# A change to a kernel

A Trainium2 kernel in raw Bass for eight cores. Each change is traced through the code before it is run; then its result is given, and at the end why.

## The inputs

From the reference program:

~~~python
kernel_name = 'mk_seq_preln_d1_jaxref_4096_05d227'
def setup_inputs(seed: int = 0):
    np.random.seed(seed)
    _w = jnp.asarray
    def _L0_attn_setup():
        import jax, jax.numpy as jnp
        import numpy as np
        DIM = 4096
        N_HEADS = 32
        HEAD_DIM = DIM // N_HEADS
        key = jax.random.key(seed)
        k0, k1, k2, k3, k4 = jax.random.split(key, 5)
        B, T = (2, 2048)
        x = jax.random.normal(k0, (B, T, DIM), dtype=jnp.float32)
        s = 1.0 / np.sqrt(DIM)
        wq = jax.random.normal(k1, (DIM, DIM), dtype=jnp.float32) * s
        wk = jax.random.normal(k2, (DIM, HEAD_DIM), dtype=jnp.float32) * s
        wv = jax.random.normal(k3, (DIM, HEAD_DIM), dtype=jnp.float32) * s
        wo = jax.random.normal(k4, (DIM, DIM), dtype=jnp.float32) * s
        return {'x': x, 'wq': wq, 'wk': wk, 'wv': wv, 'wo': wo}
    _L0_attn_in = _L0_attn_setup()
    def _L0_ffn_setup():
        import jax, jax.numpy as jnp
        import numpy as np
        B, S, D, O, E, R = (2, 4096, 4096, 4096, 8, 16)
        TOP_K = 2
        SCALING = 32.0 / 16.0
        key = jax.random.key(seed)
        k = jax.random.split(key, 6)
        x = jax.random.normal(k[0], (B, S, D), dtype=jnp.float32)
        W_base = jax.random.normal(k[1], (O, D), dtype=jnp.float32) * 0.02
        b_base = jax.random.normal(k[2], (O,), dtype=jnp.float32) * 0.02
        W_router = jax.random.normal(k[3], (E, D), dtype=jnp.float32) * 0.01
        lora_A = jax.random.normal(k[4], (E, R, D), dtype=jnp.float32) * (1.0 / np.sqrt(D))
        lora_B = jax.random.normal(k[5], (E, O, R), dtype=jnp.float32) * 0.02
        return {'x': x, 'W_base': W_base, 'b_base': b_base, 'W_router': W_router, 'lora_A': lora_A, 'lora_B': lora_B}
    _L0_ffn_in = _L0_ffn_setup()
    _d = {
        "L0_attn_x": _L0_attn_in["x"],
        "L0_attn_wq": _L0_attn_in["wq"],
        "L0_attn_wk": _L0_attn_in["wk"],
        "L0_attn_wv": _L0_attn_in["wv"],
        "L0_attn_wo": _L0_attn_in["wo"],
        "L0_ffn_W_base": _L0_ffn_in["W_base"],
        "L0_ffn_b_base": _L0_ffn_in["b_base"],
        "L0_ffn_W_router": _L0_ffn_in["W_router"],
        "L0_ffn_lora_A": _L0_ffn_in["lora_A"],
        "L0_ffn_lora_B": _L0_ffn_in["lora_B"],
    }
    _x0 = _d["L0_attn_x"]
    _d["L0_attn_x"] = jax.random.normal(jax.random.fold_in(jax.random.key(seed), 1), (1, 8192, 4096), dtype=_x0.dtype)
    del _x0
    return _d
~~~

## The kernel

This version passes the check below. Parts that the changes do not touch are left out, as marked.

~~~python
import contextlib
import numpy as np
import ml_dtypes
import concourse.bass as bass
import concourse.mybir as mybir
from concourse.bass_utils import run_bass_kernel_spmd
from concourse.alu_op_type import AluOpType as OP
F32 = mybir.dt.float32
BF16 = mybir.dt.bfloat16
AF = mybir.ActivationFunctionType
bf = ml_dtypes.bfloat16
D = 4096
# ... lines 13 to 15 left out
NEARLY = 8
NENT = 64
SCALE = 1.0 / float(np.sqrt(128.0))
# ... lines 19 to 26 left out
         + [(s, tt) for half in (LOW, HIGH) for s in (6, 7) for tt in half]
         + [(s, tt) for half in (LOW, HIGH) for s in (8, 9, 10) for tt in half]
         + [(s, tt) for s in range(11, 16) for tt in range(8)])
UNIT_OF = {u: n for n, u in enumerate(UNITS)}
FINAL_UNIT = [max(n for n, u in enumerate(UNITS) if u[0] == s) for s in range(16)]
QUARTER_UNIT = [UNIT_OF[(7, 3)] - 1 + (10 * k) // 16 for k in range(16)] + [
    UNIT_OF[(8, 0)] + (3 * k) // 4 for k in range(16)]
QUARTERS_AT = {n: [k for k in range(32) if QUARTER_UNIT[k] == n] for n in QUARTER_UNIT}
ROUTER_AT = {QUARTER_UNIT[4 * tt + 3] + 1: tt for tt in range(8)}
EXPERT_AT = {QUARTER_UNIT[4 * tt + 3] + 2: tt for tt in range(8)}
def n_batches(e):
    return e // 2 + 1
FIRST_BATCH = [sum(n_batches(x) for x in range(e)) for e in range(NENT + 1)]
NBATCH = FIRST_BATCH[NENT]
# ... lines 41 to 46 stand in the diff
        p -= NU
    return AT_POS.get(p)
def sums_of(e):
    n, first = (e + 1) // 4, FIRST_BATCH[e]
    parts = max(1, (n + 3) // 4)
    out = []
    for i in range(parts):
        size = n // parts + (i < n % parts)
        rest = (e + 1) % 4 if i == parts - 1 else 0
        out.append((e, first, size, rest >= 2, rest % 2 == 1))
        first += 2 * size
    return out
SUMS = [x for e in range(NENT) for x in sums_of(e)]
SUMS_BY = [sum(1 for x in SUMS if x[0] < e) for e in range(NENT + 1)]
def last_batch(k):
    e, first, size, pair, single = SUMS[k]
    return first + 2 * size + pair + single - 1
STEPS = [(k, i) for k in range(len(SUMS)) for i in range(1, max(SUMS[k][2], 1) + 1)]
def is_end(n):
    k, i = STEPS[n]
    return i == max(SUMS[k][2], 1)
END_STEP = {STEPS[n][0]: n for n in range(len(STEPS)) if is_end(n)}
STEP_OF = {}
for n, (k, i) in enumerate(STEPS):
    first = SUMS[k][1]
    reads = range(first + 2 * i if i > 1 else first, first + 2 * i + 2)
    for b in (range(first, last_batch(k) + 1) if is_end(n) else reads):
        STEP_OF.setdefault(b, n)
def sum_ticks():
    add, den, inv = [], [], []
    for n, (k, i) in enumerate(STEPS):
        e, first = SUMS[k][0], SUMS[k][1]
        if not is_end(n):
            add.append(first + 2 * i + 1)
            continue
        a = max(last_batch(k), den[SUMS[k - NRED][0]] if k >= NRED else 0)
        add.append(a)
        if k == SUMS_BY[e + 1] - 1:
            d = max(a + (6 if e >= 12 else 4), den[-1] + 1 if e else 0)
            den.append(d)
            inv.append((d, d + 1) if e >= 12 else (d, d))
    for b in range(NBATCH):
        old = before_in_slot(b)
        assert old is None or add[STEP_OF[old]] < b
    assert add == sorted(add)
    return add, den, inv
NRED = 4
ADD_TICK, DEN_TICK, INV_TICK = sum_ticks()
# ... lines 95 to 101 stand in the diff
        if b + 1 == FIRST_BATCH[e + 1]:
            copy.append(max(pv[b] - (e >= 12), INV_TICK[e - 1][1] if e else 0))
    assert all(pv[b] <= b + NU - 1 for b in range(NBATCH))
    return pv, copy
PV_TICK, COPY_TICK = weighted_ticks()
LAST_TICK = max(PV_TICK[-1], INV_TICK[-1][1], COPY_TICK[-1])
NBUF = 3
def buffer_uses():
    uses = []
    for tick in range(LAST_TICK + 1):
        if tick < NBATCH:
            uses.append(("scores", tick))
        uses += [("den", e) for e in range(NENT - 1) if DEN_TICK[e] == tick]
    buf = {u: n % NBUF for n, u in enumerate(uses)}
    before = {u: uses[n - NBUF] for n, u in enumerate(uses) if n >= NBUF}
    buf["den", NENT - 1] = 2
    before["den", NENT - 1] = [u for u in uses if buf[u] == 2][-1]
# ... lines 119 to 129 left out
def late_tick(tick):
    return NEARLY + (tick - WINDOW_0) // WINDOW, (tick - WINDOW_0) % WINDOW
HALVES = [(0, 0), (1, 0), (0, 1), (1, 1)] + [(ot, hh) for ot in range(2, 32) for hh in range(2)]
LAST_HALF = {ot: i for i, (ot, hh) in enumerate(HALVES)}
EARLY_QUARTER = {2 + (29 * j) // 16: j for j in range(4 * NEARLY)}
# ... lines 135 to 144 left out
        assert {u for u in at[:8 * k + 8] if u is not None} == set(range(8 * k + i + 1))
    return at
def build_nc():
    nc = bass.Bass("TRN2", target_bir_lowering=False)
    xown = nc.dram_tensor("xown", [1024, D], F32, kind="ExternalInput").ap()
    xt = nc.dram_tensor("xt", [NGROUP, 128, NCHUNK * 512], F32, kind="ExternalInput").ap()
    wqh = nc.dram_tensor("wqh", [32, 128, D], F32, kind="ExternalInput").ap()
    wkvh = nc.dram_tensor("wkvh", [128, NCHUNK * 256], F32, kind="ExternalInput").ap()
    woh = nc.dram_tensor("woh", [8, 128, NCHUNK * 512], F32, kind="ExternalInput").ap()
    wbh = nc.dram_tensor("wbh", [8, 128, NCHUNK * 512], F32, kind="ExternalInput").ap()
    bbase = nc.dram_tensor("bbase", [1, D], F32, kind="ExternalInput").ap()
    wra_in = nc.dram_tensor("wra", [128, NCHUNK * 136], F32, kind="ExternalInput").ap()
    bflat = nc.dram_tensor("bflat", [128, D], F32, kind="ExternalInput").ap()
# ... lines 158 to 163 stand in the diff
    held = contextlib.ExitStack()
    def left(stack, name, shape, dtype):
        return stack.enter_context(nc.sbuf_tensor(name, shape, dtype, side="left"))
    def right(stack, name, shape, dtype):
        return stack.enter_context(nc.sbuf_tensor(name, shape, dtype, side="right"))
    with held:
        ident = left(held, "identsb", [128, 128], BF16)
        masks = left(held, "masks", [128, 1024], BF16)
        accs = masks[:].bitcast(F32)
        diagneg, padneg = masks[:, 0:512], masks[:, 512:1024]
        ones = left(held, "ones", [128, 128], BF16)
        eps_t = left(held, "epst", [128, 1], F32)
        shift = left(held, "shift", [128, 1], F32)
        negS = left(held, "negS", [128, 2], F32)
        stats = left(held, "stats", [128, 48], F32)
        mvo = left(held, "mvo", [128, 16], F32)
        negmuo = left(held, "negmuo", [128, 8], F32)
        lnvo = left(held, "lnvo", [128, 8], F32)
        rstdo = left(held, "rstdo", [128, 8], F32)
        negmuro = left(held, "negmuro", [128, 8], F32)
        xnT = left(held, "xnT", [128, NCHUNK * 1024], BF16)
        KV = left(held, "KV", [128, 16384], BF16)
        qr = left(held, "qr", [128, 9 * 4096], BF16)
        pk = contextlib.ExitStack()
        kwork = right(pk, "kwork", [128, 5120], BF16)
        tsum = kwork[:, 0:2048]
        sqf, accx = kwork[:, 0:1024].bitcast(F32), kwork[:, 1024:2048].bitcast(F32)
# ... lines 191 to 196 stand in the diff
        xe1 = right(p2, "xe1", [128, 4096], BF16)
        p2.close()
        p3 = contextlib.ExitStack()
        uring = right(p3, "uring", [128, NU * 1024], BF16)
        red = [right(p3, f"red{i}", [128, 512], BF16) for i in range(NRED)]
        sinv = right(p3, "sinv", [128, 512], F32)
        praw = right(p3, "praw", [128, 512], F32)
        inv16 = right(p3, "inv16", [128, 16], F32)
        p3.close()
        pk.close()
        p4 = contextlib.ExitStack()
        xres = [right(p4, f"xres{i}", [128, 512], F32) for i in range(2)]
        xsum = [right(p4, f"xsum{i}", [128, 512], F32) for i in range(2)]
        x2q = [right(p4, f"x2q{i}", [128, 1024], F32) for i in range(2)]
        xn2q = [right(p4, f"xn2q{i}", [128, 1024], BF16) for i in range(2)]
        biasb = [right(p4, f"biasb{i}", [128, 512], F32) for i in range(2)] + [masks[:].bitcast(F32)]
        wra = right(p4, "wrasb", [128, NCHUNK * 136], BF16)
        h_wT = right(p4, "h_wT", [128, 1024], BF16)
        hw = right(p4, "hw", [128, 128], BF16)
        st2 = right(p4, "st2", [128, 8 * 48], F32)
        mv2 = right(p4, "mvn2", [128, 16], F32)
        negmu2 = right(p4, "negmu2", [128, 8], F32)
        rstd2 = right(p4, "rstdn2", [128, 8], F32)
        negmur2 = right(p4, "negmurn2", [128, 8], F32)
        lnv2 = right(p4, "lnvn2", [128, 8], F32)
        lg = right(p4, "lg", [128, 8], F32)
        m1 = right(p4, "m1", [128, 1], F32)
        negm1 = right(p4, "negm1", [128, 1], F32)
        ee = right(p4, "ee", [128, 8], F32)
        mask1 = right(p4, "mask1", [128, 8], F32)
        lg2 = right(p4, "lg2", [128, 8], F32)
        m2 = right(p4, "m2", [128, 1], F32)
        mask2 = right(p4, "mask2", [128, 8], F32)
        sel2 = right(p4, "sel2", [128, 8], F32)
        es = right(p4, "es", [128, 8], F32)
        ssum5 = right(p4, "ssum5", [128, 1], F32)
        srec = right(p4, "srec", [128, 1], F32)
        ww = right(p4, "ww", [128, 8], F32)
# ... lines 235 to 251 left out
        def u_t(b, n, at=0):
            s = (POS[b] % NU) * 1024 + at * 512
            return uring[:, s:s + n * 512]
# ... lines 255 to 267 left out
        def stat_bank(g):
            return esb if g < NEARLY else kvb
        def k_bank(g):
            return kps[g % 2] if g < NEARLY else kvb
        def v_bank(g):
            return vps[g % 2] if g < NEARLY else kvb
# ... lines 274 to 276 left out
        semstack = contextlib.ExitStack()
        def sem(name):
            return semstack.enter_context(nc.semaphore(f"sem_{name}"))
        with semstack:
            c_setup, g_const = sem("c_setup"), sem("g_const")
            c_xo = [sem(f"c_xo{i}") for i in range(4)]
            d_st, d_ag, d_nm, d_te = (sem(n) for n in ("d_st", "d_ag", "d_nm", "d_te"))
            a_lno, a_rso, a_nro, a_ap, a_te, p_tx = (
                sem(n) for n in ("a_lno", "a_rso", "a_nro", "a_ap", "a_te", "p_tx"))
            c_wkv, c_wkvl, p_S, a_S = sem("c_wkv"), sem("c_wkvl"), sem("p_S"), sem("a_S")
            c_wq = [sem(f"c_wq{i}") for i in range(2)]
            p_q, a_q = sem("p_q"), sem("a_q")
            c_xe = [sem(f"c_xe{i}") for i in range(2)]
# ... lines 290 to 295 stand in the diff
                sem(n) for n in ("p_k", "d_kr", "d_k", "p_v", "d_vr", "d_v", "p_vt", "a_vt"))
            p_sc, a_exp, p_pv, d_pv, d_t, d_red, p_den, d_rec, d_ri, d_rb, d_raw = (
                sem(n) for n in ("p_sc", "a_exp", "p_pv", "d_pv", "d_t", "d_red", "p_den", "d_rec", "d_ri", "d_rb", "d_raw"))
            c_w = [sem(f"c_w{i}") for i in range(3)]
            c_res = [sem(f"c_res{i}") for i in range(2)]
            c_sum = [sem(f"c_sum{i}") for i in range(2)]
            c_x2q = [sem(f"c_x2q{i}") for i in range(2)]
            c_wra, c_lb = sem("c_wra"), sem("c_lb")
            c_bias = [sem(f"c_bias{i}") for i in range(3)]
            p_y, d_y, d_bs, d_xb = sem("p_y"), sem("d_y"), sem("d_bs"), sem("d_xb")
            d_ag2, d_nm2, a_ln2, a_rs2, a_nr2, a_ap2 = (
                sem(n) for n in ("d_ag2", "d_nm2", "a_ln2", "a_rs2", "a_nr2", "a_ap2"))
            p_tx2, d_te2, p_r, a_lgx, d_rt, a_ee, d_hw, p_ht, a_ht = (
                sem(n) for n in ("p_tx2", "d_te2", "p_r", "a_lgx", "d_rt", "a_ee", "d_hw", "p_ht", "a_ht"))
# ... lines 310 to 312 left out
            def after_attention(e):
                e.wait_ge(p_pv, NBATCH)
                e.wait_ge(p_den, NENT)
                e.wait_ge(d_raw, NENT)
# ... lines 317 to 320 left out
            def pe(t):
# ... lines 322 to 340 left out
                def stat_part(g, part, xs):
                    t.wait_ge(d_sq, 8 * (g - NEARLY) + part + 1)
# ... lines 343 to 352 left out
                    if part == 7:
                        t.wait_ge(p_sq, 8 * (g - NEARLY) + 8)
                        t.nop().then_inc(p_st, 1)
                def mean(g):
                    if g >= NEARLY:
                        t.wait_ge(a_st, g - NEARLY + 1)
                        if g == NEARLY:
# ... lines 360 to 368 left out
                def mean_square(g):
                    if g >= NEARLY:
# ... lines 371 to 383 left out
                def early_quarter(j):
# ... lines 385 to 395 left out
                    if q == 3:
                        k.then_inc(p_k, 1)
# ... lines 398 to 436 left out
                def late_part(tick):
                    g, o = late_tick(tick)
                    if not NEARLY <= g < NGROUP:
                        return
                    if o in STAT_AT:
                        part = STAT_AT[o]
                        jq = 4 * (g - NEARLY) + part // 2
# ... lines 444 to 451 left out
                    if o in KEY_AT:
# ... lines 453 to 456 left out
                        jq = 4 * (g - NEARLY) + c // 8
                        ins = t.matmul(kvb, wkv_late(c, 0), xl[jq % NL][:, (c % 8) * 512:(c % 8 + 1) * 512],
                                       start=(c == 0), stop=(c == NCHUNK - 1))
                        if c == NCHUNK - 1:
                            ins.then_inc(p_k, 1)
                    if o in VALUE_AT:
# ... lines 463 to 465 left out
                        jq = 4 * (g - NEARLY) + c // 8
# ... lines 467 to 472 left out
                def free_buffer(what, n):
                    old = BEFORE.get((what, n))
                    if old is None:
                        return
                    if old[0] == "scores":
                        t.wait_ge(a_exp, old[1] + 1)
                    else:
                        t.wait_ge(d_rec, old[1] + 1)
                def scores(b):
                    e, tiles = BATCHES[b]
                    if b == 0:
                        t.wait_ge(a_q, 64)
                        t.wait_ge(c_mask, 32)
                    if b == 1:
# ... lines 487 to 499 stand in the diff
                            ins = t.matmul(to, ident[:], m[:], start=False, stop=m is masks[-1])
# ... lines 501 to 518 stand in the diff
                    ins.then_inc(p_den, 1)
                weighed, done = 0, 0
                for b in range(LAST_TICK + 1):
                    if b < NBATCH:
                        scores(b)
                    while weighed < NBATCH and PV_TICK[weighed] <= b:
                        weighted(weighed)
                        weighed += 1
                    while done < NENT - 1 and DEN_TICK[done] <= b:
                        denominators(done)
                        done += 1
                    if b < NBATCH:
                        late_part(b)
                assert weighed == NBATCH and done == NENT - 1
# ... lines 533 to 556 left out
                t.wait_ge(a_exp, NBATCH)
                for n, (s, tt) in enumerate(UNITS):
                    if n == 1:
                        denominators(NENT - 1)
# ... lines 561 to 581 left out
                    ins.then_inc(p_y, 1)
            def act(s):
# ... lines 584 to 601 left out
                    s.wait_ge(p_tx, n + 1)
                    s.copy(xnT3[:, 8 * q:8 * q + 8, tt * 128:(tt + 1) * 128],
                           ptx[n % 4].rearrange("p (c n) -> p c n", c=8)).then_inc(a_te, 1)
                def copy_query(hid):
                    ot, hh = HALVES[hid]
                    s.wait_ge(p_q, hid + 1)
                    s.copy(qr[:, 4096 + hh * 16384:4096 + (hh + 1) * 16384].rearrange(
                               "p (k h r) -> p k h r", k=32, h=32)[:, :, ot, :],
                           qps[hid % 2].rearrange("p (k r) -> p k r", k=32)).then_inc(a_q, 1)
                def early_squares(j, r):
                    if r == 0:
                        s.wait_ge(c_xe[j % 2], 16 * (j // 2 + 1))
                    if 8 * j + r >= 1:
                        s.wait_ge(d_as, 8 * j + r)
# ... lines 616 to 623 stand in the diff
                    s.copy(kB[:], kvb).then_inc(a_mu, 1)
                def inverse_std(g):
                    s.wait_ge(d_var, g + 1)
                    s.activation(kC[:], kC[:], AF.Ln, bias=eps_t[:], scale=1.0).then_inc(a_lnk, 1)
                    s.wait_ge(a_lnk, g + 1)
                    s.activation(kC[:], kC[:], AF.Exp, bias=0.0, scale=-0.5).then_inc(a_rsk, 1)
                def copy_values(g):
                    s.wait_ge(p_vt, g + 1)
                    s.copy(KV[:, 8192 + g * 512:8192 + (g + 1) * 512],
                           kvb.bitcast(BF16)[:, 0:512]).then_inc(a_vt, 1)
                own_norm(0)
                for tt in range(8):
                    if tt + 1 < 8:
                        own_norm(tt + 1)
# ... lines 638 to 648 left out
                        s.wait_ge(p_S, 1)
                        s.activation(negS[:], kvb[:, 0:2], AF.Identity, bias=0.0,
                                     scale=-1.0).then_inc(a_S, 1)
                    j = EARLY_QUARTER.get(hid - 1)
                    if j is not None and j % 4 == 3:
                        copy_mean(j // 4)
                        inverse_std(j // 4)
                    j = EARLY_QUARTER.get(hid - 3)
                    if j is not None and j % 4 == 3:
                        copy_values(j // 4)
                    if now is not None:
                        for r in range(4, 8):
                            early_squares(now, r)
# ... lines 662 to 672 stand in the diff
                    g, o = late_tick(tick)
                    if not NEARLY <= g < NGROUP:
                        return
                    if o == STAT_COPY_AT:
                        copy_stats(g)
                    if o == MEAN_COPY_AT:
                        copy_mean(g)
                    if o == INVERSE_AT:
                        inverse_std(g)
                    if o == VALUE_COPY_AT:
                        copy_values(g)
                for b in range(NBATCH):
                    exponentials(b)
# ... lines 686 to 738 left out
            def dve(v):
                after_setup(v)
                def own_stats(tt):
# ... lines 742 to 750 left out
                    v.tensor_scalar(negmuo[:, tt:tt + 1], mvo[:, 2 * tt:2 * tt + 1], -1.0, None,
                                    OP.mult).then_inc(d_nm, 1)
# ... lines 753 to 757 left out
                def early_sums(j, r):
                    g, q, k = j // 4, j % 4, 8 * j + r
                    x = xe[j % 2][:, r * 512:(r + 1) * 512]
                    first, last = q == 0 and r == 0, q == 3 and r == 7
# ... lines 762 to 767 left out
                    if first:
                        v.tensor_copy(accx, x).then_inc(d_ax, 1)
                    else:
                        v.tensor_tensor(kA if last else accx, accx, x, OP.add).then_inc(d_ax, 1)
# ... lines 772 to 774 left out
                    if first:
                        v.tensor_copy(accs, sqf).then_inc(d_as, 1)
                    else:
                        v.tensor_tensor(kC if last else accs, accs, sqf, OP.add).then_inc(d_as, 1)
                def squares(g, part, xs):
                    if 8 * (g - NEARLY) + part >= 1:
                        v.wait_ge(p_sq, 8 * (g - NEARLY) + part)
                    x = xs[:, (part % 2) * 2048:(part % 2 + 1) * 2048]
                    v.tensor_tensor(sq, x, x, OP.mult).then_inc(d_sq, 1)
                def variance(g):
                    v.wait_ge(a_mu, g + 1)
                    v.wait_ge(p_ex, g + 1)
                    v.tensor_tensor(kC[:], kB[:], kB[:], OP.mult).then_inc(d_mm, 1)
                    v.wait_ge(d_mm, g + 1)
                    v.tensor_tensor(kC[:], stat_bank(g), kC[:], OP.subtract).then_inc(d_var, 1)
                def scaled_mean(g):
# ... lines 791 to 808 stand in the diff
                        v.wait_ge(p_vt, g)
                    v.scalar_tensor_tensor(vT[:], kB[:], negS[:, 1:2], kA[:],
                                           OP.mult, OP.add).then_inc(d_v, 1)
                own_stats(0)
                own_stats(1)
                for tt in range(8):
                    if tt + 2 < 8:
                        own_stats(tt + 2)
                    own_copy(4 * tt + 1)
                    own_copy(4 * tt + 3)
                for hid in range(2, 64):
                    now = EARLY_QUARTER.get(hid)
                    if now is not None:
                        for r in range(4):
                            early_sums(now, r)
                    j = EARLY_QUARTER.get(hid - 1)
                    if j is not None and j % 4 == 3:
                        g = j // 4
                        variance(g)
                        scaled_mean(g)
                        keys(g)
                        values(g)
                    if now is not None:
                        for r in range(4, 8):
                            early_sums(now, r)
                folds = 0
# ... lines 835 to 843 stand in the diff
                    nonlocal folds
# ... lines 845 to 855 stand in the diff
                        x = tsum if size >= 2 else u_t(first, 4)
                        v.tensor_tensor(half, x[:, 0:1024], x[:, 1024:2048], OP.add).then_inc(d_t, 1)
                        folds += 1
                        v.wait_ge(d_t, folds)
                    if size and pair:
                        v.tensor_tensor(half, half, u_t(rest, 2), OP.add).then_inc(d_t, 1)
                        folds += 1
                        v.wait_ge(d_t, folds)
                    if not size and not pair:
                        v.tensor_copy(to, u_t(rest, 1)).then_inc(d_red, 1)
                    elif not single:
                        v.tensor_tensor(to, half[:, 0:512], half[:, 512:1024], OP.add).then_inc(d_red, 1)
                    else:
                        v.tensor_tensor(to, half[:, 0:512], half[:, 512:1024], OP.add).then_inc(d_t, 1)
# ... lines 870 to 884 stand in the diff
                                 sinv[:].rearrange("p (b j) -> p b j", b=16)[:, :, 0:1]).then_inc(d_ri, 1)
                def normalise(e):
                    tt, k8 = e // 8, e % 8
                    v.wait_ge(d_ri, e + 1)
                    v.transpose(sinv[:].rearrange("p (b j) -> p b j", b=16),
                                inv16[:].unsqueeze(2).to_broadcast([128, 16, 32])).then_inc(d_rb, 1)
                    v.wait_ge(d_rb, e + 1)
                    v.wait_ge(d_pv, e + 1)
                    v.tensor_tensor(raw3[:, tt, :].rearrange("p (h k r) -> p h k r", h=32, k=8)[:, :, k8, :],
                                    praw[:].rearrange("p (h r) -> p h r", h=32),
                                    sinv[:].rearrange("p (h r) -> p h r", h=32),
                                    OP.mult).then_inc(d_raw, 1)
                def late_part(tick):
                    g, o = late_tick(tick)
                    if not NEARLY <= g < NGROUP:
                        return
                    if o in SQUARES_AT:
                        part = SQUARES_AT[o]
                        jq = 4 * (g - NEARLY) + part // 2
                        v.wait_ge(c_xl[jq % NL], 16 * (jq // NL + 1))
                        squares(g, part, xl[jq % NL])
                    if o == VARIANCE_AT:
                        variance(g)
                    if o == SCALED_MEAN_AT:
                        scaled_mean(g)
                    if o == KEYS_AT:
                        keys(g)
# ... lines 912 to 918 stand in the diff
                        if inverted == normalised:
                            invert(inverted)
                            inverted += 1
                        if INV_TICK[normalised][1] > b:
                            break
                        if copied == normalised:
                            copy_weighted(copied)
                            copied += 1
                        normalise(normalised)
                        normalised += 1
                    while copied < NENT and COPY_TICK[copied] <= b:
                        copy_weighted(copied)
                        copied += 1
# ... lines 932 to 937 left out
                assert steps_done == len(STEPS) and normalised == NENT and copied == NENT
                def copy_quarter(n):
                    tt, q = n // 4, n % 4
                    v.wait_ge(p_tx2, n + 1)
                    if q == 0:
                        v.wait_ge(p_y, UNIT_OF[(7, tt)] + 1)
                    v.tensor_copy(qr[:, tt * 4096 + q * 1024:tt * 4096 + (q + 1) * 1024],
                                  ptq[n % 2]).then_inc(d_te2, 1)
                def route(tt):
# ... lines 947 to 952 left out
                    v.tensor_scalar(negm1[:], m1[:], -1.0, None, OP.mult).then_inc(d_rt, 1)
                    v.wait_ge(d_rt, r0 + 2)
                    v.tensor_scalar(mask1[:], lg[:], m1[:], None, OP.is_equal).then_inc(d_rt, 1)
                    v.wait_ge(d_rt, r0 + 3)
                    v.scalar_tensor_tensor(lg2[:], mask1[:], -1e30, lg[:], OP.mult,
                                           OP.add).then_inc(d_rt, 1)
# ... lines 959 to 961 left out
                    v.tensor_scalar(mask2[:], lg2[:], m2[:], None, OP.is_equal).then_inc(d_rt, 1)
# ... lines 963 to 974 left out
                    v.tensor_scalar(ww[:], es[:], srec[:], 2.0, OP.mult, OP.mult).then_inc(d_rt, 1)
# ... lines 976 to 979 left out
                    v.tensor_tensor(hw[:].rearrange("p (e r) -> p e r", e=8),
                                    pr[:, 8:136].rearrange("p (e r) -> p e r", e=8),
                                    ww[:].unsqueeze(2).to_broadcast([128, 8, 16]),
                                    OP.mult).then_inc(d_hw, 1)
                after_attention(v)
                for n, (s, tt) in enumerate(UNITS):
                    for k in QUARTERS_AT.get(n, ()):
                        copy_quarter(k)
                    if n in ROUTER_AT:
                        route(ROUTER_AT[n])
                    v.wait_ge(c_res[n % 2], 16 * (n // 2 + 1))
                    if s >= 8:
                        v.wait_ge(c_bias[s % 3], 16 * ((s - 8) // 3 + 1))
# ... lines 993 to 1003 stand in the diff
                        v.wait_ge(d_y, n + 1)
                        v.bn_stats(st2[:, tt * 48 + s * 6:tt * 48 + (s + 1) * 6],
                                   xsum[n % 2][:]).then_inc(d_bs, 1)
                    if s == 7:
                        v.wait_ge(d_bs, n + 1)
                        v.bn_aggr(mv2[:, 2 * tt:2 * tt + 2],
                                  st2[:, tt * 48:(tt + 1) * 48]).then_inc(d_ag2, 1)
                        v.wait_ge(d_ag2, tt + 1)
                        v.tensor_scalar(negmu2[:, tt:tt + 1], mv2[:, 2 * tt:2 * tt + 1], -1.0, None,
                                        OP.mult).then_inc(d_nm2, 1)
            def pool(g):
                g.memset(ones[:], 1.0).then_inc(g_const, 1)
                g.memset(eps_t[:], EPS).then_inc(g_const, 1)
# ... lines 1017 to 1037 left out
                def load_late(jq):
                    if jq >= NL:
                        g.wait_ge(p_vq, jq - NL + 1)
                    g.dma_start(xl[jq % NL],
                                xt[NEARLY + jq // 4][:, (jq % 4) * 4096:(jq % 4 + 1) * 4096]).then_inc(
# ... lines 1043 to 1061 left out
                for hid in range(2, 64):
# ... lines 1063 to 1066 left out
                    if j is not None and j + 2 < 4 * NEARLY:
# ... lines 1068 to 1072 left out
                for jq in range(2, 4 * (NGROUP - NEARLY)):
                    load_late(jq)
                g.wait_ge(p_vq, 4 * (NGROUP - NEARLY))
# ... lines 1076 to 1084 left out
                for n in range(3, 16):
                    g.wait_ge(p_y, FINAL_UNIT[n - 3] + 1)
# ... lines 1087 to 1090 left out
            def sp(s):
                s.dma_start(ident[:], ident_in).then_inc(c_setup, 16)
                for tt in range(8):
                    if tt >= 4:
                        s.wait_ge(a_ap, tt - 3)
                    s.dma_start(xst[tt % 4], xown[tt * 128:(tt + 1) * 128, :]).then_inc(c_xo[tt % 4], 16)
                def load_residual(n):
                    s_, tt = UNITS[n]
                    if n >= 2:
                        s.wait_ge(d_y, n - 1)
                    if s_ < 8:
                        src = xown[tt * 128:(tt + 1) * 128, s_ * 512:(s_ + 1) * 512]
                    else:
                        stored(s, s_ - 8, tt)
                        src = x2scr[tt * 128:(tt + 1) * 128, (s_ - 8) * 512:(s_ - 7) * 512]
                    s.dma_start(xres[n % 2][:], src).then_inc(c_res[n % 2], 16)
# ... lines 1107 to 1112 stand in the diff
                load_residual(0)
                load_residual(1)
                for n, (s_, tt) in enumerate(UNITS):
                    s.wait_ge(d_y, n + 1)
                    dst = x2scr if s_ < 8 else out_d
                    s.dma_start(dst[tt * 128:(tt + 1) * 128, (s_ % 8) * 512:(s_ % 8 + 1) * 512],
                                xsum[n % 2][:]).then_inc(c_sum[n % 2], 16)
                    if n + 2 < 128:
                        load_residual(n + 2)
                s.wait_ge(c_sum[0], 1024)
                s.wait_ge(c_sum[1], 1024)
            with nc.Block() as block:
                @block.tensor
                def _(t):
# ... lines 1127 to 1141 left out
def kernel(L0_attn_x, L0_attn_wq, L0_attn_wk, L0_attn_wv, L0_attn_wo,
           L0_ffn_W_base, L0_ffn_b_base, L0_ffn_W_router, L0_ffn_lora_A,
           L0_ffn_lora_B):
    x = np.ascontiguousarray(np.asarray(L0_attn_x, dtype=np.float32).reshape(T, D))
    wq = np.asarray(L0_attn_wq, dtype=np.float32)
    wk = np.asarray(L0_attn_wk, dtype=np.float32)
    wv = np.asarray(L0_attn_wv, dtype=np.float32)
    wo = np.asarray(L0_attn_wo, dtype=np.float32)
    wb = np.asarray(L0_ffn_W_base, dtype=np.float32)
    bb = np.asarray(L0_ffn_b_base, dtype=np.float32)
    wr = np.asarray(L0_ffn_W_router, dtype=np.float32)
    la_ = np.asarray(L0_ffn_lora_A, dtype=np.float32)
    lb = np.asarray(L0_ffn_lora_B, dtype=np.float32)
    def slices(w, width):
        n = w.shape[1] // width
        return np.ascontiguousarray(
            w.reshape(NCHUNK, 128, n, width).transpose(2, 1, 0, 3).reshape(n, 128, NCHUNK * width))
    wqh = slices(wq, 128)
    woh = slices(wo, 512)
    wbh = slices(wb.T, 512)
    wkvh = slices(np.concatenate([wk, wv], axis=1), 256)[0]
    wra = slices(np.concatenate([wr, la_.reshape(128, D)], axis=0).T, 136)[0]
    bbase = np.ascontiguousarray(bb[None, :])
    bflat = np.ascontiguousarray(lb.transpose(0, 2, 1).reshape(128, D))
# ... lines 1166 to 1171 stand in the diff
    if not _NC_CACHE:
        _NC_CACHE.append(build_nc())
    nc = _NC_CACHE[0]
    xu = x.reshape(512, 16, D)
    in_maps = []
    for i in range(8):
        xp = np.zeros((512, 16, D), np.float32)
        for p, u in enumerate(core_layout(i)):
            if u is not None:
                xp[p] = xu[u]
# ... lines 1182 to 1188 stand in the diff
        })
    res = run_bass_kernel_spmd(nc, in_maps, core_ids=list(range(8)))
    out = np.empty((64, 8, 16, D), np.float32)
    for i in range(8):
        out[:, i] = np.asarray(res.results[i]["out"]).reshape(64, 16, D)
    return out.reshape(1, T, D)
~~~

## The check

Each version is built for the chip and then run in the instruction-level simulator with its race detector on. The run must end, and the outputs must be finite and agree with the reference within bounds. A version can fail by a data race, a semaphore race, a deadlock, NaN or inf, wrong values, a read of memory that it has not written, or a refusal by the build. The simulator fills memory that was never written with NaN and refuses most reads of bytes that still belong to an earlier tile.

## Change 1, to the kernel above

~~~diff
--- before.py
+++ after.py
@@ -41,6 +41,11 @@
 BATCHES = [(e, [j for j in (2 * b, 2 * b + 1) if j <= e]) for e in range(NENT) for b in range(n_batches(e))]
 POS = [sum(2 * ((n_batches(x) + 1) // 2) for x in range(e)) + i for e in range(NENT) for i in range(n_batches(e))]
 AT_POS = {p: b for b, p in enumerate(POS)}
+MASKED_FROM = 12
+FIRSTS = {FIRST_BATCH[e]: e for e in range(MASKED_FROM, NENT)}
+LASTS = {FIRST_BATCH[e + 1] - 1: e for e in range(MASKED_FROM, NENT)}
+def masks_by(b):
+    return sum(1 for x in FIRSTS if x <= b) + sum(1 for x in LASTS if x <= b)
 def before_in_slot(b):
     p = POS[b] - NU
     while p >= 0 and p not in AT_POS:
@@ -95,7 +100,7 @@
 def weighted_ticks():
     pv, copy = [], []
     for b, (e, tiles) in enumerate(BATCHES):
-        t = b + 3
+        t = b + 3 + (b in LASTS)
         if b == FIRST_BATCH[e] and e >= 1:
             t = max(t, copy[e - 1] + (4 if e >= 12 else 2))
         pv.append(max(t, pv[-1] if b else 0))
@@ -158,6 +163,8 @@
     ident_in = nc.dram_tensor("identc", [128, 128], BF16, kind="ExternalInput").ap()
     diag_in = nc.dram_tensor("diagc", [128, 512], BF16, kind="ExternalInput").ap()
     pad_in = nc.dram_tensor("padc", [128, 512], BF16, kind="ExternalInput").ap()
+    keep_in = nc.dram_tensor("keepc", [128, 16], BF16, kind="ExternalInput").ap()
+    real_in = nc.dram_tensor("realc", [128, 1], F32, kind="ExternalInput").ap()
     sel_in = nc.dram_tensor("selc", [128, 256], F32, kind="ExternalInput").ap()
     out_d = nc.dram_tensor("out", [1024, D], F32, kind="ExternalOutput").ap()
     x2scr = nc.dram_tensor("x2scr", [1024, D], F32).ap()
@@ -191,6 +198,8 @@
         kA, kB, kC = (kwork[:, 2048 + i * 1024:3072 + i * 1024].bitcast(F32) for i in range(3))
         sel = right(pk, "selsb", [128, 256], F32)
         mean_w = sel[:, 0:128]
+        keep = right(pk, "keep", [128, 16], BF16)
+        real = right(pk, "real", [128, 1], F32)
         vT = right(pk, "vT", [128, 512], BF16)
         p2 = contextlib.ExitStack()
         wq = [right(p2, f"wq{i}", [128, D], BF16) for i in range(2)]
@@ -290,6 +299,7 @@
             c_xl = [sem(f"c_xl{i}") for i in range(NL)]
             d_sq, p_sq, p_eq, p_vq = sem("d_sq"), sem("p_sq"), sem("p_eq"), sem("p_vq")
             a_sqf, d_as, d_ax, c_mask, c_sel = (sem(n) for n in ("a_sqf", "d_as", "d_ax", "c_mask", "c_sel"))
+            c_keep, d_mk = sem("c_keep"), sem("d_mk")
             p_st, a_st, p_mu, a_mu, p_ex = (sem(n) for n in ("p_st", "a_st", "p_mu", "a_mu", "p_ex"))
             d_mm, d_var, a_lnk, a_rsk, d_mr = (sem(n) for n in ("d_mm", "d_var", "a_lnk", "a_rsk", "d_mr"))
             p_k, d_kr, d_k, p_v, d_vr, d_v, p_vt, a_vt = (
@@ -487,13 +497,13 @@
                         t.wait_ge(d_k, NEARLY)
                     if b == 2:
                         t.wait_ge(d_v, NEARLY)
+                    free_buffer("scores", b)
                     if e % 4 == 0 and e in tiles:
                         t.wait_ge(d_k, e // 4 + 1)
                         t.wait_ge(a_vt, e // 4 + 1)
-                    free_buffer("scores", b)
                     for i, j in enumerate(tiles):
                         to = big[BUF["scores", b]][:, i * 512:(i + 1) * 512]
-                        masks = [m for m, on in ((padneg, j == 0), (diagneg, j == e)) if on]
+                        masks = [m for m, on in ((padneg, j == 0), (diagneg, j == e)) if on and e < MASKED_FROM]
                         ins = t.matmul(to, key_tile(j), qr[:, 4096 + e * 512:4096 + (e + 1) * 512],
                                        start=True, stop=not masks)
                         for m in masks:
@@ -501,18 +511,20 @@
                     ins.then_inc(p_sc, 1)
                 def weighted(b):
                     e, tiles = BATCHES[b]
+                    t.wait_ge(a_exp, b + 1)
+                    if b in FIRSTS or b in LASTS:
+                        t.wait_ge(d_mk, masks_by(b))
+                    if b == FIRST_BATCH[e] and e >= 1:
+                        t.wait_ge(d_pv, e)
                     if b == 0:
                         t.wait_ge(d_v, NEARLY)
-                    if b == FIRST_BATCH[e] and e >= 1:
-                        t.wait_ge(d_pv, e)
-                    t.wait_ge(a_exp, b + 1)
                     for i, j in enumerate(tiles):
                         ins = t.matmul(ppv, value_tile(j), u_t(b, 1, i),
                                        start=(j == 0), stop=(j == e))
                     ins.then_inc(p_pv, 1)
                 def denominators(e):
+                    t.wait_ge(d_red, END_STEP[SUMS_BY[e + 1] - 1] + 1)
                     free_buffer("den", e)
-                    t.wait_ge(d_red, END_STEP[SUMS_BY[e + 1] - 1] + 1)
                     for k in range(SUMS_BY[e], SUMS_BY[e + 1]):
                         ins = t.matmul(big[BUF["den", e]][:, 0:512], ones[:], red[k % NRED][:],
                                        start=(k == SUMS_BY[e]), stop=(k == SUMS_BY[e + 1] - 1))
@@ -616,8 +628,8 @@
                     s.activation(sqf, xe[j % 2][:, r * 512:(r + 1) * 512], AF.Square,
                                  bias=0.0, scale=1.0).then_inc(a_sqf, 1)
                 def copy_stats(g):
+                    s.wait_ge(p_st, g - NEARLY + 1)
                     s.wait_ge(d_v, g)
-                    s.wait_ge(p_st, g - NEARLY + 1)
                     s.copy(kA[:], stat_bank(g)).then_inc(a_st, 1)
                 def copy_mean(g):
                     s.wait_ge(p_mu, g + 1)
@@ -662,11 +674,11 @@
                 def exponentials(b):
                     e, tiles = BATCHES[b]
                     n = len(tiles) * 512
+                    s.wait_ge(p_sc, b + 1)
                     old = before_in_slot(b)
                     if old is not None:
                         s.wait_ge(p_pv, old + 1)
                         s.wait_ge(d_red, STEP_OF[old] + 1)
-                    s.wait_ge(p_sc, b + 1)
                     s.activation(u_t(b, len(tiles)), big[BUF["scores", b]][:, 0:n], AF.Exp, bias=shift[:],
                                  scale=SCALE).then_inc(a_exp, 1)
                 def late_part(tick):
@@ -791,18 +803,18 @@
                     v.wait_ge(a_rsk, g + 1)
                     v.tensor_tensor(kB[:], kB[:], kC[:], OP.mult).then_inc(d_mr, 1)
                 def keys(g):
+                    v.wait_ge(p_k, g + 1)
                     v.wait_ge(d_mr, g + 1)
-                    v.wait_ge(p_k, g + 1)
                     v.tensor_tensor(kA[:], k_bank(g), kC[:], OP.mult).then_inc(d_kr, 1)
                     v.wait_ge(d_kr, g + 1)
                     v.scalar_tensor_tensor(KV[:, g * 512:(g + 1) * 512], kB[:], negS[:, 0:1], kA[:],
                                            OP.mult, OP.add).then_inc(d_k, 1)
                 def values(g):
-                    v.wait_ge(d_k, g + 1)
                     if g < NEARLY:
                         v.wait_ge(p_v, g + 1)
                     else:
                         v.wait_ge(p_vq, 4 * (g - NEARLY) + 4)
+                    v.wait_ge(d_k, g + 1)
                     v.tensor_tensor(kA[:], v_bank(g), kC[:], OP.mult).then_inc(d_vr, 1)
                     v.wait_ge(d_vr, g + 1)
                     if g >= 1:
@@ -835,9 +847,11 @@
                 def add_quad(n):
                     k, i = STEPS[n]
                     first = SUMS[k][1]
+                    v.wait_ge(a_exp, first + 2 * i + 2)
+                    if SUMS[k][0] >= MASKED_FROM:
+                        v.wait_ge(d_mk, masks_by(first))
                     if n >= 1:
                         v.wait_ge(d_red, n)
-                    v.wait_ge(a_exp, first + 2 * i + 2)
                     x = u_t(first, 4) if i == 1 else tsum
                     v.tensor_tensor(tsum, x, u_t(first + 2 * i, 4), OP.add).then_inc(d_red, 1)
                 def end_sum(n):
@@ -845,11 +859,13 @@
                     k = STEPS[n][0]
                     e, first, size, pair, single = SUMS[k]
                     rest = first + 2 * size
+                    v.wait_ge(a_exp, last_batch(k) + 1)
+                    if e >= MASKED_FROM:
+                        v.wait_ge(d_mk, masks_by(last_batch(k)))
+                    if n >= 1:
+                        v.wait_ge(d_red, n)
                     if k >= NRED:
                         v.wait_ge(p_den, SUMS[k - NRED][0] + 1)
-                    if n >= 1:
-                        v.wait_ge(d_red, n)
-                    v.wait_ge(a_exp, last_batch(k) + 1)
                     to = red[k % NRED][:]
                     half = tsum[:, 0:1024] if size else u_t(rest, 2)
                     if size:
@@ -870,15 +886,23 @@
                         folds += 1
                         v.wait_ge(d_t, folds)
                         v.tensor_tensor(to, to, u_t(rest + pair, 1), OP.add).then_inc(d_red, 1)
+                def drop_pads(b):
+                    v.wait_ge(a_exp, b + 1)
+                    v.tensor_scalar(u_t(b, 1), u_t(b, 1), real[:, 0:1], None, OP.mult).then_inc(d_mk, 1)
+                def drop_later_keys(b):
+                    u = u_t(b, 1, len(BATCHES[b][1]) - 1)[96:128, :].rearrange("p (h r) -> p h r", h=32)
+                    v.wait_ge(a_exp, b + 1)
+                    v.tensor_tensor(u, u, keep[96:128, :].unsqueeze(1).to_broadcast([32, 32, 16]),
+                                    OP.min).then_inc(d_mk, 1)
                 def copy_weighted(e):
+                    v.wait_ge(p_pv, FIRST_BATCH[e + 1])
                     if e >= 1:
                         v.wait_ge(d_raw, e)
-                    v.wait_ge(p_pv, FIRST_BATCH[e + 1])
                     v.tensor_copy(praw[:], ppv).then_inc(d_pv, 1)
                 def invert(e):
+                    v.wait_ge(p_den, e + 1)
                     if e >= 1:
                         v.wait_ge(d_raw, e)
-                    v.wait_ge(p_den, e + 1)
                     v.transpose(sinv[:], big[BUF["den", e]][:, 0:512]).then_inc(d_rec, 1)
                     v.wait_ge(d_rec, e + 1)
                     v.reciprocal(inv16[:].unsqueeze(2),
@@ -912,7 +936,12 @@
                     if o == VALUES_AT:
                         values(g)
                 steps_done, inverted, normalised, copied = 0, 0, 0, 0
+                v.wait_ge(c_keep, 32)
                 for b in range(LAST_TICK + 1):
+                    if b in FIRSTS:
+                        drop_pads(b)
+                    if b in LASTS:
+                        drop_later_keys(b)
                     if b < NBATCH:
                         late_part(b)
                     while normalised < NENT and INV_TICK[normalised][0] <= b:
@@ -993,11 +1022,11 @@
                         v.tensor_tensor(xres[n % 2][:], xres[n % 2][:], biasb[s % 3][:],
                                         OP.add).then_inc(d_xb, 1)
                         v.wait_ge(d_xb, n - 63)
+                    v.wait_ge(p_y, n + 1)
                     if n >= 2:
                         v.wait_ge(c_sum[n % 2], 16 * (n // 2))
                     if 2 <= n < 66:
                         v.wait_ge(d_bs, n - 1)
-                    v.wait_ge(p_y, n + 1)
                     v.tensor_tensor(xsum[n % 2][:], yps[n % NB], xres[n % 2][:],
                                     OP.add).then_inc(d_y, 1)
                     if s < 8:
@@ -1107,6 +1136,8 @@
                 s.wait_ge(d_as, 32 * NEARLY)
                 s.dma_start(diagneg[:], diag_in).then_inc(c_mask, 16)
                 s.dma_start(padneg[:], pad_in).then_inc(c_mask, 16)
+                s.dma_start(keep[:], keep_in).then_inc(c_keep, 16)
+                s.dma_start(real[:], real_in).then_inc(c_keep, 16)
                 s.wait_ge(p_ex, NEARLY)
                 s.dma_start(sel[:], sel_in).then_inc(c_sel, 16)
                 after_attention(s)
@@ -1166,6 +1197,7 @@
     ident = np.eye(128, dtype=bf)
     key, col = np.arange(128)[:, None], np.arange(512)[None, :]
     diag = np.ascontiguousarray(np.where(key - 112 > col % 16, MASKED, 0.0).astype(bf))
+    keep = np.ascontiguousarray(np.where(key - 112 > col[:, :16], 0.0, 3e38).astype(bf))
     sel = np.zeros((128, 256), np.float32)
     sel[[0, 32], 0:128] = 1.0 / D
     sel[[64, 96], 128:256] = 1.0 / D
@@ -1182,7 +1214,9 @@
         xt = np.ascontiguousarray(
             xp.reshape(NGROUP, 512, NCHUNK, 128).transpose(0, 3, 2, 1).reshape(NGROUP, 128, NCHUNK * 512))
         pad = np.where((key >= 16 * i) & (key < 112), MASKED, 0.0) + 0.0 * col
+        real = np.ascontiguousarray(np.where((key >= 16 * i) & (key < 112), 0.0, 1.0).astype(np.float32))
         in_maps.append({
+            "keepc": keep, "realc": real,
             "xown": np.ascontiguousarray(xu[i::8].reshape(1024, D)), "xt": xt, "wqh": wqh, "wkvh": wkvh,
             "woh": woh, "wbh": wbh, "bbase": bbase, "wra": wra, "bflat": bflat, "identc": ident,
             "diagc": diag, "padc": np.ascontiguousarray(pad.astype(bf)), "selc": sel,
~~~

### Trace

1. The hunks, in order.
 - Host tables: MASKED_FROM = 12, FIRSTS (first batch of each e ≥ 12), LASTS (last batch), masks_by(b).
 - weighted_ticks: t gains 1 on LASTS batches.
 - DRAM: keepc [128,16] BF16 and realc [128,1] F32. SBUF: keep and real on stack pk. Semaphores: c_keep, d_mk.
 - PE: scores drops the mask matmuls for e ≥ 12. weighted waits d_mk on FIRSTS and LASTS. Several waits swap places in scores, weighted and denominators.
 - ACT: waits swap in copy_stats and exponentials.
 - DVE: waits swap. add_quad and end_sum wait d_mk. drop_pads and drop_later_keys are new and are issued at the top of each tick. c_keep is waited once.
 - SP: two loads. Host: keep and real arrays.

2. Are the moved waits harmless? Each swap stays within one run of waits before the same instruction on the same engine, so the set required before that instruction is unchanged. In values, `v.wait_ge(d_k, g + 1)` still precedes the read of kC. These close.

3. Are the mask values right? real is 0 for key in [16i, 112) and 1 elsewhere, the same keys as pad. Padded rows of xp are zeros, so their scores stay finite and the product is 0. keep is 0 where key - 112 > r and 3e38 elsewhere, and 3e38 fits bf16. A key below 112 is never cut, so partitions 96:128 suffice. The columns are (h r) with r = 16, which equals col % 16. Exponentials are positive, so min with 3e38 leaves the value and min with 0 gives 0.

4. Are the operands legal? drop_pads takes a [128,1] fp32 pointer scalar on bf16 data, all starting at partition 0. In drop_later_keys both SBUF inputs and the output start at partition 96, so the mixed-quadrant hazard that the Trainium skill's VectorE page warns of does not arise inside the instruction. The broadcast is a zero step in a free dimension, shape [32,32,16] on both sides.

5. Who writes keep and real first? SP loads both, 16 + 16 on c_keep, and DVE waits `c_keep, 32` before the tick loop. They lie on pk beside vT, and pk lasts through attention. The growth is 36 bytes plus padding; no space total can be formed. `keep` is 32 bytes and `real` four, so element alignment holds.

6. Does d_mk count properly? For e = 12, n_batches = 7, so first and last are different batches. FIRST_BATCH[12] = 42 (1+1+2+2+3+3+4+4+5+5+6+6), so FIRSTS begins at 42 and LASTS at 48. masks_by(42) = 1, masks_by(48) = 2, masks_by(49) = 3 (first of e = 13). DVE issues the drops in batch order, one per batch, so the n-th increment is the n-th drop. weighted(48) waits 2, which is correct.

7. Can the new DVE wait at tick b cause a deadlock? drop at tick b waits `a_exp, b + 1`. That exponential needs scores(b), p_pv of the slot's old batch and d_red of its step. The assertion `add[STEP_OF[old]] < b` puts the sum in an earlier DVE tick. PE's work up to scores(b) in tick b needs weighted and denominators of ticks below b, whose d_mk, d_pv and d_red come from DVE ticks below b. A den buffer of tick d needs invert at tick d or d + 1, also early enough for its reuse. The extra tick moves PV of a last batch to b + 4, copy to b + 3 and the next first to about first + 6. `pv[b] <= b + NU - 1` then needs NU ≥ 7. NU's definition is left out, so nothing is claimed from it. No cycle appears in the printed lines.

8. Does the sum wait for both masks? end_sum waits `masks_by(last_batch(k))`, which covers a drop on the last batch. add_quad waits only `masks_by(first)`. Can add_quad itself read a LASTS batch? It reads `u_t(first + 2 * i, 4)`, that is batches first+2i and first+2i+1, for i = 1 .. size-1. The highest batch is first + 2·size - 1. last_batch(k) is first + 2·size + pair + single - 1. The two are equal when pair = single = 0 in the last part of e, that is when (e+1) % 4 = 0.

9. Numbers for e = 15. n = 4, parts = 1, size = 4, rest = 0. FIRST_BATCH[15] = 42+7+7+8 = 64, and its batches are 64..71. LASTS holds 71. Step i = 1 reads 64..67, i = 2 reads 68..69, and i = 3 reads `u_t(70, 4)`: batches 70 and 71. Tile j = 15 of batch 71 is the one drop_later_keys(71) rewrites in place. The wait is masks_by(64): firsts 42, 49, 56, 64 and lasts 48, 55, 63 make 7. drop_later_keys(71) is the eighth increment, so the wait is already met without it.

10. Does another wait order it? ADD_TICK for this step is first + 7 = 71, the tick in which the drop is issued at the top. `a_exp, 72` is the drop's own condition and says nothing of its completion. `d_red, n` names the previous add, at tick 69, issued before the drop. Between them in tick 71: normalise of e = 14 falls at INV_TICK = 63+6 and 63+7, i.e. 69 and 70; copy_weighted(14) falls about tick 66. late_part may run, depending on WINDOW constants that are left out.

11. The same shape recurs at e = 19, 23, .. 63. For e = 63: n = 16, four parts of size 4, and the last part's i = 3 reads the last batch of e with masks_by(first) again one short. invert and normalise of e = 62 fall only 6 and 7 ticks after its end, far from the last batch of 32. So thirteen such places exist, and late_part could at most cover some.

12. Is program order on DVE enough? The Trainium skill's VectorE page states that the pipeline drain does not make a same-engine read-after-write safe. This code itself waits d_t between dependent folds. The same page models an instruction whose input quadrant changes, as here from quadrant 3 to 0, as held until earlier ones finish. That is a modelled timing property, not a semaphore edge; a race detector that follows waits would still see an unordered write and read of partitions 96..127.

13. Other places. The next exponential into the slot waits p_pv, and weighted waits d_mk for masked batches, so overwriting is ordered. add_quad's read of the first batch is covered by masks_by(first).

14. Weighing: the values, counts, liveness and loads hold. The fault is add_quad reading a last batch that drop_later_keys has just rewritten, with d_mk one short for e = 15, 19, .. 63. The unordered pair exists on every schedule; stale values are only possible on some. The forecast is a data race on uring.

Verdict before the run: it fails with a data race (chance of passing: 10 in 100).

### Result

The version failed with a data race.

~~~text
RaceCondition: Single-core race (core 0)
READ(uring) without proper synchronization with prior op WRITE(uring) which is DVE instruction #812, but this READ is only synchronized with DVE instructions through #810.
Prior Instruction I-23859 : DVE TensorTensor out=[dt.bfloat16@uring_set+794112:[[8192, 32], [1, 512]]] in=[dt.bfloat16@uring_set+794112:[[8192, 32], [1, 512]], dt.bfloat16@keep_set+1536:[[16, 32], [0, 32], [1, 16]]] op=AluOpType.min  update:S[sem_d_mk]++1
Current Instruction I-23863 : DVE TensorTensor out=[dt.bfloat16@kwork_set:[[5120, 128], [1, 2048]]] in=[dt.bfloat16@kwork_set:[[5120, 128], [1, 2048]], dt.bfloat16@uring_set+6144:[[8192, 128], [1, 2048]]] op=AluOpType.add  update:S[sem_d_red]++1
~~~

## Trying a fix

Steps 8 and 9 found it: offset 794112 is slot 7, second tile, on partitions 96:128, written by `drop_later_keys`; the add at 6144 reads slots 6 and 7. `masks_by(first)` must become the count up to the last batch read. `end_sum` already counts that far.

~~~diff
--- before.py
+++ after.py
@@ -850,5 +850,5 @@
                     v.wait_ge(a_exp, first + 2 * i + 2)
                     if SUMS[k][0] >= MASKED_FROM:
-                        v.wait_ge(d_mk, masks_by(first))
+                        v.wait_ge(d_mk, masks_by(first + 2 * i + 1))
                     if n >= 1:
                         v.wait_ge(d_red, n)
~~~

For batches 70 and 71 the wait becomes masks_by(71) = 8, which includes the drop. ADD_TICK is first + 2 * i + 1, and that tick's drop is issued at its top, before the sums if the left-out loop follows that table, so no deadlock is expected. Adds that read no last batch keep their counts. A later fault that the early race hid remains the main risk; the printed waits of `weighted` and `end_sum` look complete. Chance of passing: 88 in 100.

The patched version passed the check.

The run confirms that the race is gone and that the check finds no later fault behind it; the patched version was not run on a chip. The patch cures the fault. It gives up only the chance that the add starts before the same tick's drop has finished, and keeps the whole change. The forecast's loop that issues the sums is left out, so its order rested on a guess, which the pass bears out. No other printed reader shows the slip.

## Why change 1 failed

A read after a write on VectorE needs a wait or an explicit drain that covers the write: the detector demands it, and the Trainium skill's VectorE page says that the automatic pipeline drain does not supply it. Before the change only the exponentials wrote these slots, and `a_exp` covered them. For a chip that page gives a model, which holds an instruction whose start quadrant changes until earlier ones finish. Harm on a chip: not run.

The trace in hindsight. Steps 8 to 10 decided it, and their counts hold, as do the thirteen groups of step 11.

Step 7 has one false phrase, "invert at tick d or d + 1": `inv.append((d, d + 1) if e >= 12 else (d, d))` puts invert at d in both cases, and d + 1 is normalise. Step 10 makes the same slip when it puts normalise of e = 14 at 69 and 70: 69 is its invert and 70 its normalise.

Step 7 left NU open; the message's stride of 8192 over 1024 gives 8, which meets its bound of 7. Step 10 left `late_part` open; the message shows that it did not order the reported pair. The patched version keeps the lines that the other steps closed.

To carry over. When an in-place edit of a ring slot is added, every later reader of the edited bytes, on the same engine or another, must be ordered after the edit. Where one count covers several batches, take it up to the last edited batch that the reader reads; a count taken at its first batch can fall short.
